# A change to a kernel

A Trainium2 kernel in Tile. Each change is traced through the code before it is run; then its result is given, and at the end why.

## The inputs

The reference program's inputs, by name, type and shape:

~~~text
x: float32 [64, 32, 256]
ctx_512: float32 [64, 257, 128]
L0_xattn_Wq: float32 [256, 1024]
L0_xattn_Wk: float32 [128, 1024]
L0_xattn_Wv: float32 [128, 1024]
L0_xattn_Wo: float32 [1024, 256]
L0_xattn_bo: float32 [256]
L0_attn_Wq: float32 [256, 256]
L0_attn_bq: float32 [256]
L0_attn_Wk: float32 [256, 256]
L0_attn_bk: float32 [256]
L0_attn_Wv: float32 [256, 256]
L0_attn_bv: float32 [256]
L0_attn_Wo: float32 [256, 256]
L0_attn_bo: float32 [256]
L0_attn_nrope_freq: float32 [1]
L0_ffn_Wr: float32 [8, 256]
L0_ffn_br: float32 [8]
L0_ffn_Wl1: float32 [8, 256, 1024]
L0_ffn_bl1: float32 [8, 1024]
L0_ffn_Wl2: float32 [8, 512, 256]
L0_ffn_bl2: float32 [8, 256]
L0_ffn_biases_N: float32 [8]
~~~

## The kernel

This version passes the check below.

~~~python
import math
from contextlib import ExitStack
import concourse.bass as bass
import concourse.tile as tile
from concourse import mybir
from concourse.masks import make_identity
from concourse._compat import with_exitstack
FP = mybir.dt.float32
U32 = mybir.dt.uint32
AF = mybir.ActivationFunctionType
ALU = mybir.AluOpType
AX = mybir.AxisListType
PSUM = bass.MemoryType.PSUM
P = 128
D = 256
TOK = 2048
NT = TOK // P
SEQ = 32
NB = 64
KVD = 128
M = 257
MC = 2
ML = MC * P
XH = 16
HD = 64
AH = 4
NE = 8
HID = 512
CAP = TOK
RW = D + NE + 1
NBK = (2 * TOK) // P + NE - 1
W1LEN = 2 * 2 * HID + 8
W2LEN = 4 * D
WBUF = 3
EPS = 1e-5
BASE = 10000.0
MIN_L = 1.0 - 17 / 100.0
SDT_L = (BASE - MIN_L * BASE) * 2.0
ANGLE = 2.0 * math.pi / (SEQ - 1)
QK_SCALE = HD**-0.5
@with_exitstack
def block_kernel(
    ctx: ExitStack,
    tc: tile.TileContext,
    x: bass.AP,
    ctx_t: bass.AP,
    ctx_a: bass.AP,
    ctx_last: bass.AP,
    xwq_t: bass.AP,
    xwk_t: bass.AP,
    xwv_t: bass.AP,
    xwo: bass.AP,
    xbo: bass.AP,
    awqkv: bass.AP,
    abqkv: bass.AP,
    awo: bass.AP,
    abo: bass.AP,
    freq: bass.AP,
    wr_t: bass.AP,
    br: bass.AP,
    bias_n: bass.AP,
    wall1: bass.AP,
    wall2: bass.AP,
    b2: bass.AP,
    out: bass.AP,
):
    nc = tc.nc
    SP = mybir.EngineType.SP
    ctx.enter_context(tc.manual_schedule(engines={SP}))
    const = ctx.enter_context(tc.tile_pool(name="const", bufs=1))
    ps = ctx.enter_context(tc.tile_pool(name="ps", bufs=3, space=PSUM))
    copies = [0]
    def evacuate(dst, src):
        copies[0] += 1
        if copies[0] % 2:
            nc.vector.tensor_copy(dst, src)
        else:
            nc.scalar.copy(dst, src)
    ident = const.tile([P, P], FP, name="ident")
    make_identity(nc, ident)
    minus_half = const.tile([P, 1], FP, name="minus_half")
    nc.gpsimd.memset(minus_half, -0.5)
    zero = const.tile([P, 1], FP, name="zero")
    nc.gpsimd.memset(zero, 0.0)
    half_pi = const.tile([P, 1], FP, name="half_pi")
    nc.gpsimd.memset(half_pi, math.pi / 2)
    expert_id = const.tile([P, NE], FP, name="expert_id")
    nc.gpsimd.iota(
        expert_id, [[1, NE]], base=0, channel_multiplier=0, allow_small_or_imprecise_dtypes=True
    )
    def load(dst, src):
        nc.sync.dma_start(out=dst, in_=src)
    xs = [const.tile([P, D], FP, name=f"x{t}") for t in range(NT)]
    xbo_bc = const.tile([P, D], FP, name="xbo_bc")
    w_qk = const.tile([P, XH, 2, KVD], FP, name="w_qk")
    w_vo = const.tile([P, XH, D], FP, name="w_vo")
    attn = ExitStack()
    kvp = attn.enter_context(tc.tile_pool(name="kv", bufs=2))
    def load_context(t):
        kvT = kvp.tile([P, 4, M], FP, tag="kvT", name=f"kvT{t}")
        kvA = kvp.tile([P, 4, MC, KVD], FP, tag="kvA", name=f"kvA{t}")
        load(kvT, ctx_t[:, 4 * t : 4 * t + 4, :])
        load(kvA, ctx_a[:, 4 * t : 4 * t + 4, :, :])
        return kvT, kvA
    setup = ExitStack()
    raw = setup.enter_context(tc.tile_pool(name="raw", bufs=1))
    xwq_sb = raw.tile([P, XH // 2, D], FP, name="xwq_sb")
    xwk_sb = raw.tile([P, XH // 2, KVD], FP, name="xwk_sb")
    xwv_sb = raw.tile([P, XH // 2, KVD], FP, name="xwv_sb")
    xwo_sb = raw.tile([P, XH // 2, D], FP, name="xwo_sb")
    load(xwq_sb, xwq_t.rearrange("(c p) k -> p c k", p=P))
    load(xwk_sb, xwk_t.rearrange("(c p) k -> p c k", p=P))
    for t in range(2):
        load(xs[t], x[t * P : (t + 1) * P, :])
    load(xwv_sb, xwv_t.rearrange("(c p) k -> p c k", p=P))
    load(xwo_sb, xwo.rearrange("(c p) k -> p c k", p=P))
    context0 = load_context(0)
    last_sb = const.tile([P, NB], FP, name="last_sb")
    load(last_sb, ctx_last)
    load(xbo_bc, xbo.partition_broadcast(P))
    for h in range(XH):
        c, r = h // 2, (h % 2) * HD
        pq = ps.tile([P, 2, KVD], FP, tag="s", name=f"pq{h}")
        for k in range(2):
            nc.tensor.matmul(
                pq[:, k, :],
                xwq_sb[r : r + HD, c, k * P : (k + 1) * P],
                xwk_sb[r : r + HD, c, :],
                start=True,
                stop=True,
            )
        if h % 2:
            nc.vector.tensor_scalar_mul(w_qk[:, h, :, :], pq, QK_SCALE)
        else:
            nc.scalar.mul(w_qk[:, h, :, :], pq, QK_SCALE)
    for h in range(XH):
        c, r = h // 2, (h % 2) * HD
        pv = ps.tile([P, D], FP, tag="t", name=f"pv{h}")
        nc.tensor.matmul(
            pv, xwv_sb[r : r + HD, c, :], xwo_sb[r : r + HD, c, :], start=True, stop=True
        )
        evacuate(w_vo[:, h, :], pv)
    u_last = tc.dram_tile([4, NB * 4, D], FP, name="u_last")
    u_sb = raw.tile([P, XH // 2, D], FP, name="u_sb")
    for c in range(XH // 2):
        pu = ps.tile([P, D], FP, tag="t", name=f"pu{c}")
        for r in range(2):
            nc.tensor.matmul(
                pu[r * NB : (r + 1) * NB, :], last_sb, w_vo[:, 2 * c + r, :],
                start=True, stop=True,
            )
        evacuate(u_sb[:, c, :], pu)
    for h4 in range(4):
        r = h4 % 2 * NB
        load(
            u_last[h4].rearrange("(s g) d -> s g d", g=4),
            u_sb[r : r + NB, :, :].rearrange("p (g i) d -> p g i d", i=2)[:, :, h4 // 2, :],
        )
    setup.close()
    awqkv_sb = const.tile([P, 2, 3 * D], FP, name="awqkv_sb")
    awo_sb = const.tile([P, 2, D], FP, name="awo_sb")
    abqkv_bc = const.tile([P, 3 * D], FP, name="abqkv_bc")
    abo_bc = const.tile([P, D], FP, name="abo_bc")
    wr_sb = const.tile([P, 2, NE], FP, name="wr_sb")
    br_bc = const.tile([P, NE], FP, name="br_bc")
    bn_bc = const.tile([P, NE], FP, name="bn_bc")
    b2_sb = const.tile([NE, D], FP, name="b2_sb")
    base = const.tile([P, 1], FP, name="base")
    load(base, freq.partition_broadcast(P))
    load(awqkv_sb, awqkv.rearrange("(c p) k -> p c k", p=P))
    load(abqkv_bc, abqkv.partition_broadcast(P))
    load(awo_sb, awo.rearrange("(c p) k -> p c k", p=P))
    load(abo_bc, abo.partition_broadcast(P))
    load(wr_sb, wr_t.rearrange("(c p) k -> p c k", p=P))
    load(br_bc, br.partition_broadcast(P))
    load(bn_bc, bias_n.partition_broadcast(P))
    load(b2_sb, b2)
    cos = const.tile([P, 1, 16], FP, name="cos")
    sin = const.tile([P, 1, 16], FP, name="sin")
    with tc.tile_pool(name="rope", bufs=1) as rp:
        pos = rp.tile([P, 1], FP, name="pos")
        for s in range(P // SEQ):
            nc.gpsimd.iota(
                pos[s * SEQ : (s + 1) * SEQ, :],
                [[0, 1]],
                base=0,
                channel_multiplier=1,
                allow_small_or_imprecise_dtypes=True,
            )
        expo = rp.tile([P, 16], FP, name="expo")
        nc.gpsimd.iota(
            expo, [[-1, 16]], base=0, channel_multiplier=0, allow_small_or_imprecise_dtypes=True
        )
        expo16 = rp.tile([P, 16], FP, name="expo16")
        nc.vector.tensor_scalar(expo16, expo, 1.0 / 16.0, None, ALU.mult)
        sig = rp.tile([P, 1], FP, name="sig")
        nc.scalar.activation(sig, base, AF.Sigmoid, bias=zero)
        base2 = rp.tile([P, 1], FP, name="base2")
        nc.vector.tensor_scalar(base2, sig, SDT_L, MIN_L * BASE, ALU.mult, ALU.add)
        base16 = rp.tile([P, 16], FP, name="base16")
        nc.vector.tensor_copy(base16, base2.to_broadcast([P, 16]))
        inv_freq = rp.tile([P, 16], FP, name="inv_freq")
        nc.gpsimd.tensor_tensor(inv_freq, base16, expo16, ALU.pow)
        ang = rp.tile([P, 16], FP, name="ang")
        nc.vector.tensor_scalar(ang, inv_freq, pos, ANGLE, ALU.mult, ALU.mult)
        s4 = rp.tile([P, 16], FP, name="s4")
        c4 = rp.tile([P, 16], FP, name="c4")
        nc.scalar.activation(s4, ang, AF.Sin, bias=zero, scale=0.25)
        nc.scalar.activation(c4, ang, AF.Sin, bias=half_pi, scale=-0.25)
        s2 = rp.tile([P, 16], FP, name="s2")
        c2 = rp.tile([P, 16], FP, name="c2")
        nc.vector.scalar_tensor_tensor(s2, s4, 2.0, c4, ALU.mult, ALU.mult)
        nc.vector.tensor_mul(c2, s4, s4)
        nc.vector.tensor_scalar(c2, c2, -2.0, 1.0, ALU.mult, ALU.add)
        nc.vector.scalar_tensor_tensor(sin[:, 0, :], s2, 2.0, c2, ALU.mult, ALU.mult)
        nc.vector.tensor_mul(s4, s2, s2)
        nc.vector.tensor_scalar(cos[:, 0, :], s4, -2.0, 1.0, ALU.mult, ALU.add)
    routed = tc.dram_tile([NE * CAP, RW], FP, name="routed")
    diag = [const.tile([P, AH, P], FP, name=f"diag{i}") for i in range(2)]
    for d in diag:
        nc.gpsimd.memset(d, 0.0)
    u_ring = [const.tile([P, D], FP, name=f"u{i}") for i in range(3)]
    p_last = [
        [const.tile([P, 32], FP, name=f"p_last{i}_{b}") for b in range(4)] for i in range(2)
    ]
    for u in u_ring:
        nc.gpsimd.memset(u, 0.0)
    for ring in p_last:
        for p in ring:
            nc.gpsimd.memset(p, 0.0)
    def iota(shape, pattern, base, by_partition, name):
        it = const.tile([P] + shape, FP, name=name)
        nc.gpsimd.iota(
            it,
            pattern,
            base=base,
            channel_multiplier=by_partition,
            allow_small_or_imprecise_dtypes=True,
        )
        return it
    ones = const.tile([P, P], FP, name="ones")
    nc.gpsimd.memset(ones, 1.0)
    before = iota([P], [[1, P]], 0, -1, "before")
    nc.vector.tensor_scalar(before, before, 0.0, None, ALU.is_gt)
    region = iota([1, NE], [[0, 1], [CAP, NE]], 0, 0, "region")
    expert_id2 = iota([2, NE], [[0, 2], [1, NE]], 0, 0, "expert_id2")
    upto = iota([NE, NE], [[1, NE], [-1, NE]], 0, 0, "upto")
    nc.vector.tensor_scalar(upto, upto, 0.0, None, ALU.is_ge)
    blk = iota([NBK, NE], [[1, NBK], [0, NE]], 0, 0, "blk")
    blk_expert = iota([NBK, NE], [[0, NBK], [1, NE]], 0, 0, "blk_expert")
    blk1 = iota([NBK, 1], [[1, NBK], [0, 1]], 0, 0, "blk1")
    row = iota([1], [[0, 1]], 0, 1, "row")
    minus_spare = iota([1], [[0, 1]], -TOK, -1, "minus_spare")
    token = iota([NT], [[P, NT]], 0, 1, "token")
    seen = const.tile([P, NE], FP, name="seen")
    nc.gpsimd.memset(seen, 0.0)
    none = const.tile([P, 1, RW], FP, name="none")
    nc.gpsimd.memset(none, 0.0)
    load(out[TOK : TOK + P, :], none[:, 0, :D])
    with attn:
        qp = attn.enter_context(tc.tile_pool(name="q", bufs=3))
        pp = attn.enter_context(tc.tile_pool(name="p", bufs=3))
        ptp = attn.enter_context(tc.tile_pool(name="pt", bufs=2))
        wk = attn.enter_context(tc.tile_pool(name="wk", bufs=2))
        sm = attn.enter_context(tc.tile_pool(name="sm", bufs=4))
        def normed(t, name, xn=None):
            st = sm.tile([P, 6], FP, tag="st", name=f"st{name}{t}")
            mv = sm.tile([P, 2], FP, tag="mv", name=f"mv{name}{t}")
            nc.vector.bn_stats(st, xs[t])
            nc.vector.bn_aggr(mv, st)
            ve = sm.tile([P, 1], FP, tag="ve", name=f"ve{name}{t}")
            nc.vector.tensor_scalar(ve, mv[:, 1:2], EPS, None, ALU.add)
            rstd = sm.tile([P, 1], FP, tag="rstd", name=f"rstd{name}{t}")
            nc.gpsimd.tensor_tensor(rstd, ve, minus_half, ALU.pow)
            if xn is None:
                xn = wk.tile([P, D], FP, tag="xn", name=f"xn{name}{t}")
            nc.vector.tensor_scalar(xn, xs[t], mv[:, 0:1], rstd, ALU.subtract, ALU.mult)
            return xn
        def transposed(dst, src, n, name):
            pt = ps.tile([P, n, P], FP, tag="t", name=f"tr{name}")
            for k in range(n):
                nc.tensor.transpose(pt[:, k, :], src[:, k * P : (k + 1) * P], ident)
            evacuate(dst, pt)
        def load_last(t):
            for h4 in range(4):
                load(
                    u_ring[t % 3][h4 * 32 : h4 * 32 + 16, :],
                    u_last[h4, 16 * t : 16 * t + 16, :],
                )
        queries = {}
        def cross_queries(c):
            xqT = wk.tile([P, 2, 2 * P], FP, tag="xqT", name=f"xqT{c}")
            for j in range(2):
                t = 2 * c + j
                xn = normed(t, "q")
                transposed(xqT[:, :, j * P : (j + 1) * P], xn, 2, f"q{t}")
            qs = [qp.tile([P, 4, XH, SEQ], FP, tag="q", name=f"q{2 * c + j}") for j in range(2)]
            for j in range(2):
                queries[2 * c + j] = qs[j]
            yield
            for h in range(XH):
                pq = ps.tile([P, 2 * P], FP, tag="a", bufs=2, name=f"pq{c}_{h}")
                for k in range(2):
                    nc.tensor.matmul(
                        pq, w_qk[:, h, k, :], xqT[:, k, :], start=(k == 0), stop=(k == 1)
                    )
                for j in range(2):
                    evacuate(
                        qs[j][:, :, h, :],
                        pq[:, j * P : (j + 1) * P].rearrange("p (b n) -> p b n", n=SEQ),
                    )
                if h % 2:
                    yield
        def cross_probs(t, b, kvT):
            qb = queries[t][:, b, :, :].rearrange("p h n -> p (h n)")
            sums = sm.tile([P, 4], FP, tag="sums", name=f"sums{t}_{b}")
            pr = pp.tile([P, 4, M], FP, tag="pr", name=f"pr{t}_{b}")
            for g in range(4):
                s = ps.tile([P, M], FP, tag="s", name=f"s{t}_{b}_{g}")
                nc.tensor.matmul(
                    s, qb[:, g * P : (g + 1) * P], kvT[:, b, :], start=True, stop=True
                )
                nmx = sm.tile([P, 1], FP, tag="nmx", name=f"nmx{t}_{b}_{g}")
                nc.vector.tensor_reduce(nmx, s, AX.X, ALU.max, negate=True)
                nc.scalar.activation(
                    pr[:, g, :], s, AF.Exp, bias=nmx, accum_out=sums[:, g : g + 1]
                )
            inv = sm.tile([P, 4], FP, tag="inv", name=f"inv{t}_{b}")
            nc.vector.reciprocal(inv, sums)
            for g in range(4):
                nc.vector.tensor_scalar(
                    pr[:, g, :ML], pr[:, g, :ML], inv[:, g : g + 1], None, ALU.mult
                )
            last = p_last[t % 2][b]
            nc.vector.tensor_tensor(last[:, 4 * b : 4 * b + 4], pr[:, :, ML], inv, ALU.mult)
            return pr
        def probs_transposed(t, b, pr, lastT):
            pts = []
            for j in range(MC):
                tp = ps.tile([P, 4 * P], FP, tag="t", name=f"tp{t}_{b}_{j}")
                for g in range(4):
                    nc.tensor.transpose(
                        tp[:, g * P : (g + 1) * P], pr[:, g, j * P : (j + 1) * P], ident
                    )
                pt = ptp.tile([P, 4 * P], FP, tag=f"pt{j}", name=f"pt{t}_{b}_{j}")
                if j == 0:
                    nc.vector.tensor_copy(pt, tp)
                else:
                    nc.scalar.copy(pt, tp)
                pts.append(pt)
            nc.vector.transpose(lastT[:, b, :], p_last[t % 2][b])
            return pts
        def cross_mix(t, b, pts, kvA, cT):
            pa = ps.tile([P, 4 * P], FP, tag="a", bufs=2, name=f"pa{t}_{b}")
            for j in range(MC):
                nc.tensor.matmul(
                    pa, kvA[:, b, j, :], pts[j], start=(j == 0), stop=(j == MC - 1)
                )
            nc.vector.tensor_copy(cT[:, :, b, :], pa.rearrange("p (h n) -> p h n", n=SEQ))
        def cross_output(t, cT, lastT, ut):
            xb = wk.tile([P, D], FP, tag="xb", name=f"xb{t}")
            nc.gpsimd.tensor_tensor(xb, xs[t], xbo_bc, ALU.add)
            po = ps.tile([P, D], FP, tag="a", bufs=2, name=f"po{t}")
            for h in range(XH):
                nc.tensor.matmul(
                    po,
                    cT[:, h, :, :].rearrange("p b n -> p (b n)"),
                    w_vo[:, h, :],
                    start=(h == 0),
                    stop=False,
                )
            nc.tensor.matmul(
                po, lastT.rearrange("p b n -> p (b n)"), ut, start=False, stop=True
            )
            nc.vector.tensor_tensor(xs[t], po, xb, ALU.add)
        def self_attention(t):
            xn = normed(t, "s")
            xaT = wk.tile([P, 2, P], FP, tag="xaT", name=f"xaT{t}")
            transposed(xaT, xn, 2, f"s{t}")
            yield
            qkv = wk.tile([P, 3 * D], FP, tag="qkv", name=f"qkv{t}")
            for lo, hi in ((0, 512), (512, 768)):
                pq = ps.tile([P, hi - lo], FP, tag="a", bufs=2, name=f"pqkv{t}_{lo}")
                for k in range(2):
                    nc.tensor.matmul(
                        pq, xaT[:, k, :], awqkv_sb[:, k, lo:hi], start=(k == 0), stop=(k == 1)
                    )
                nc.vector.tensor_tensor(qkv[:, lo:hi], pq, abqkv_bc[:, lo:hi], ALU.add)
            heads = qkv[:, : 2 * D].rearrange("p (h d) -> p h d", d=HD)
            x1, x2 = heads[:, :, 32:48], heads[:, :, 48:64]
            cb, sb = cos.to_broadcast([P, 2 * AH, 16]), sin.to_broadcast([P, 2 * AH, 16])
            x1s = wk.tile([P, 2 * AH, 16], FP, tag="x1s", name=f"x1s{t}")
            x2s = wk.tile([P, 2 * AH, 16], FP, tag="x2s", name=f"x2s{t}")
            nc.vector.tensor_tensor(x1s, x1, sb, ALU.mult)
            nc.vector.tensor_tensor(x2s, x2, sb, ALU.mult)
            nc.vector.tensor_tensor(x1, x1, cb, ALU.mult)
            nc.vector.tensor_tensor(x2, x2, cb, ALU.mult)
            nc.vector.tensor_tensor(x1, x1, x2s, ALU.subtract)
            nc.vector.tensor_tensor(x2, x2, x1s, ALU.add)
            yield
            qkT = wk.tile([P, 4, P], FP, tag="qkT", name=f"qkT{t}")
            transposed(qkT, qkv, 4, f"qk{t}")
            yield
            sc = wk.tile([P, 2, 2, SEQ], FP, tag="sc", name=f"sc{t}")
            mx = sm.tile([P, 2, 2, 1], FP, tag="amx", name=f"amx{t}")
            for par in range(2):
                pss = ps.tile([P, 2, SEQ], FP, tag="s", name=f"pss{t}_{par}")
                r = par * HD
                for hh in range(2):
                    for b in range(4):
                        nc.tensor.matmul(
                            pss[b * SEQ : (b + 1) * SEQ, hh, :],
                            qkT[r : r + HD, hh, b * SEQ : (b + 1) * SEQ],
                            qkT[r : r + HD, 2 + hh, b * SEQ : (b + 1) * SEQ],
                            start=True,
                            stop=True,
                        )
                nc.vector.tensor_reduce(mx[:, par, :, :], pss, AX.X, ALU.max)
                nc.vector.tensor_tensor(
                    sc[:, par, :, :],
                    pss,
                    mx[:, par, :, :].to_broadcast([P, 2, SEQ]),
                    ALU.subtract,
                )
            scf = sc.rearrange("p a h s -> p (a h) s")
            pr = wk.tile([P, AH, SEQ], FP, tag="apr", name=f"apr{t}")
            nc.scalar.activation(pr, scf, AF.Exp, bias=zero, scale=QK_SCALE)
            sums = sm.tile([P, AH, 1], FP, tag="asums", name=f"asums{t}")
            nc.vector.tensor_reduce(sums, pr, AX.X, ALU.add)
            inv = sm.tile([P, AH, 1], FP, tag="ainv", name=f"ainv{t}")
            nc.vector.reciprocal(inv, sums)
            nc.vector.tensor_tensor(pr, pr, inv.to_broadcast([P, AH, SEQ]), ALU.mult)
            dg = diag[t % 2]
            for b in range(4):
                r = slice(b * SEQ, (b + 1) * SEQ)
                nc.vector.transpose(dg[r, :, r], pr[r, :, :])
            yield
            pot = ps.tile([P, 2, P], FP, tag="a", bufs=2, name=f"pot{t}")
            for h in range(AH):
                par, hh = h % 2, h // 2
                nc.tensor.matmul(
                    pot[par * HD : (par + 1) * HD, hh, :],
                    qkv[:, 2 * D + h * HD : 2 * D + (h + 1) * HD],
                    dg[:, par * 2 + hh, :],
                    start=True,
                    stop=True,
                )
            oT = wk.tile([P, 2, P], FP, tag="oT", name=f"oT{t}")
            evacuate(oT, pot)
            yield
            xb = wk.tile([P, D], FP, tag="xb", name=f"axb{t}")
            nc.gpsimd.tensor_tensor(xb, xs[t], abo_bc, ALU.add)
            po = ps.tile([P, D], FP, tag="a", bufs=2, name=f"apo{t}")
            for k in range(2):
                nc.tensor.matmul(po, oT[:, k, :], awo_sb[:, k, :], start=(k == 0), stop=(k == 1))
            nc.vector.tensor_tensor(xs[t], po, xb, ALU.add)
        def route(t):
            xr = wk.tile([P, RW], FP, tag="xr", name=f"xr{t}")
            normed(t, "r", xr[:, 0:D])
            nc.gpsimd.tensor_copy(xr[:, RW - 1 : RW], token[:, t : t + 1])
            xT = wk.tile([P, 2, P], FP, tag="xrT", name=f"xrT{t}")
            transposed(xT, xr, 2, f"r{t}")
            yield
            pr = ps.tile([P, NE], FP, tag="s", name=f"pr{t}")
            for k in range(2):
                nc.tensor.matmul(pr, xT[:, k, :], wr_sb[:, k, :], start=(k == 0), stop=(k == 1))
            sc = sm.tile([P, NE], FP, tag="rsc", name=f"rsc{t}")
            nc.vector.tensor_tensor(sc, pr, br_bc, ALU.add)
            sel = sm.tile([P, NE], FP, tag="rsel", name=f"rsel{t}")
            nc.vector.tensor_tensor(sel, sc, bn_bc, ALU.add)
            top = sm.tile([P, 8], FP, tag="rtop", name=f"rtop{t}")
            nc.vector.max(top, sel)
            idx = sm.tile([P, 8], U32, tag="ridx", name=f"ridx{t}")
            nc.vector.max_index(idx, top, sel)
            idf = sm.tile([P, 2, 1], FP, tag="ridf", name=f"ridf{t}")
            nc.vector.tensor_copy(idf[:, :, 0], idx[:, 0:2])
            two = sm.tile([P, 2, NE], FP, tag="rtwo", name=f"rtwo{t}")
            nc.vector.tensor_tensor(
                two, expert_id2, idf.to_broadcast([P, 2, NE]), ALU.is_equal
            )
            both = sm.tile([P, NE], FP, tag="rboth", name=f"rboth{t}")
            nc.vector.tensor_tensor(both, two[:, 0, :], two[:, 1, :], ALU.add)
            nmx = sm.tile([P, 1], FP, tag="rnmx", name=f"rnmx{t}")
            nc.vector.tensor_reduce(nmx, sc, AX.X, ALU.max, negate=True)
            ex = sm.tile([P, NE], FP, tag="rex", name=f"rex{t}")
            nc.scalar.activation(ex, sc, AF.Exp, bias=nmx)
            nc.vector.tensor_tensor(ex, ex, both, ALU.mult)
            tot = sm.tile([P, 1], FP, tag="rtot", name=f"rtot{t}")
            nc.vector.tensor_reduce(tot, ex, AX.X, ALU.add)
            inv = sm.tile([P, 1], FP, tag="rinv", name=f"rinv{t}")
            nc.vector.reciprocal(inv, tot)
            ew = xr[:, D : D + NE]
            nc.vector.tensor_scalar(ew, ex, inv, None, ALU.mult)
            yield
            pk = ps.tile([P, NE], FP, tag="s", name=f"pk{t}")
            nc.tensor.matmul(pk, before, both, start=True, stop=False)
            nc.tensor.matmul(pk, ones, seen, start=False, stop=True)
            at = sm.tile([P, 1, NE], FP, tag="rat", name=f"rat{t}")
            nc.vector.tensor_tensor(at[:, 0, :], pk, region[:, 0, :], ALU.add)
            nc.vector.tensor_tensor(seen, seen, both, ALU.add)
            nc.vector.tensor_tensor(two, two, at.to_broadcast([P, 2, NE]), ALU.mult)
            slot = sm.tile([P, 2], FP, tag="rslot", name=f"rslot{t}")
            nc.vector.tensor_reduce(slot, two, AX.X, ALU.add)
            slots = sm.tile([P, 2], U32, tag="rslots", name=f"rslots{t}")
            nc.vector.tensor_copy(slots, slot)
            for k in range(2):
                nc.gpsimd.indirect_dma_start(
                    out=routed[:, :],
                    out_offset=bass.IndirectOffsetOnAxis(ap=slots[:, k : k + 1], axis=0),
                    in_=xr,
                    in_offset=None,
                )
            pw = ps.tile([NE, P], FP, tag="t", name=f"pw{t}")
            nc.tensor.transpose(pw, ew, ident)
            ewT = sm.tile([NE, P], FP, tag="rewT", bufs=2, name=f"rewT{t}")
            nc.vector.tensor_copy(ewT, pw)
            yield
            pb = ps.tile([P, D], FP, tag="a", bufs=2, name=f"pb{t}")
            nc.tensor.matmul(pb, ewT, b2_sb, start=True, stop=True)
            nc.vector.tensor_tensor(xs[t], pb, xs[t], ALU.add)
            nc.sync.dma_start(out=out[t * P : (t + 1) * P, :], in_=xs[t])
        def rest(t, cT, lastT, ut):
            cross_output(t, cT, lastT, ut)
            yield
            yield from self_attention(t)
            yield
            yield from route(t)
        kvs = {0: context0}
        for _ in cross_queries(0):
            pass
        seqs = [(t, b) for t in range(NT) for b in range(4)]
        probs = cross_probs(0, 0, kvs[0][0])
        behind, ahead = iter(()), iter(())
        for n, (t, b) in enumerate(seqs):
            if b == 0:
                cT = wk.tile([P, XH, 4, SEQ], FP, tag="cT", name=f"cT{t}")
                lastT = wk.tile([P, 4, SEQ], FP, tag="lastT", name=f"lastT{t}")
                if t + 1 < NT:
                    kvs[t + 1] = load_context(t + 1)
                if t % 2 == 0 and t + 2 < NT:
                    for j in (t + 2, t + 3):
                        load(xs[j], x[j * P : (j + 1) * P, :])
                if t % 2 == 1 and t + 1 < NT:
                    ahead = cross_queries((t + 1) // 2)
            if b == 2:
                load_last(t)
            if b == 3:
                for _ in ahead:
                    pass
            if n < NE:
                load(
                    routed[n * CAP : (n + 1) * CAP, :].rearrange("(p r) c -> p r c", p=P),
                    none.to_broadcast([P, CAP // P, RW]),
                )
            now = probs
            if n + 1 < len(seqs):
                t1, b1 = seqs[n + 1]
                probs = cross_probs(t1, b1, kvs[t1][0])
            next(behind, None)
            next(ahead, None)
            pts = probs_transposed(t, b, now, lastT)
            next(behind, None)
            next(ahead, None)
            cross_mix(t, b, pts, kvs[t][1], cT)
            next(behind, None)
            next(ahead, None)
            if b == 3:
                for _ in behind:
                    pass
                behind = rest(t, cT, lastT, u_ring[t % 3])
        for _ in behind:
            pass
    with ExitStack() as ffn:
        tb = ffn.enter_context(tc.tile_pool(name="tb", bufs=1))
        xp = ffn.enter_context(tc.tile_pool(name="xp", bufs=5))
        gp = ffn.enter_context(tc.tile_pool(name="gp", bufs=2))
        def small(shape, name, dt=FP):
            return tb.tile([P] + shape, dt, name=name)
        def over_blocks(op, a, b, name):
            by = small([NBK, NE], name + "_by")
            nc.vector.tensor_tensor(by, a, b, op)
            total = small([NBK, 1], name)
            nc.vector.tensor_reduce(total, by, AX.X, ALU.add)
            return by, total
        pc = ps.tile([P, NE], FP, tag="s", name="pc")
        nc.tensor.matmul(pc, ones, seen, start=True, stop=True)
        count = small([1, NE], "count")
        nc.vector.tensor_copy(count[:, 0, :], pc)
        rounded = small([NE], "rounded", U32)
        nc.vector.tensor_scalar(rounded, count[:, 0, :], float(P - 1), None, ALU.add)
        whole = small([NE], "whole", U32)
        nc.vector.tensor_scalar(whole, rounded, 7, None, ALU.logical_shift_right)
        nb = small([1, NE], "nb")
        nc.vector.tensor_copy(nb[:, 0, :], whole)
        nbs = small([NE, NE], "nbs")
        nc.vector.tensor_tensor(nbs, upto, nb.to_broadcast([P, NE, NE]), ALU.mult)
        last = small([1, NE], "last")
        nc.vector.tensor_reduce(last[:, 0, :], nbs, AX.X, ALU.add)
        wide = [P, NBK, NE]
        past, eb = over_blocks(ALU.is_ge, blk, last.to_broadcast(wide), "eb")
        _, begin = over_blocks(ALU.mult, past, nb.to_broadcast(wide), "begin")
        mine = small([NBK, NE], "mine")
        nc.vector.tensor_tensor(mine, blk_expert, eb.to_broadcast(wide), ALU.is_equal)
        _, many = over_blocks(ALU.mult, mine, count.to_broadcast(wide), "many")
        ebf, beginf, manyf, blkf = (a[:, :, 0] for a in (eb, begin, many, blk1))
        place = small([NBK], "place")
        nc.vector.tensor_tensor(place, blkf, beginf, ALU.subtract)
        nc.vector.tensor_scalar(place, place, float(P), row, ALU.mult, ALU.add)
        valid = small([NBK], "valid")
        nc.vector.tensor_tensor(valid, place, manyf, ALU.is_lt)
        spare = small([NBK], "spare")
        nc.vector.tensor_scalar(spare, valid, 1.0, minus_spare, ALU.subtract, ALU.mult)
        meta = small([3, NBK], "meta", U32)
        top = small([NBK], "top")
        nc.vector.tensor_tensor(top, blkf, beginf, ALU.subtract)
        nc.vector.tensor_scalar(top, top, float(P), None, ALU.mult)
        nc.vector.scalar_tensor_tensor(top, ebf, float(CAP), top, ALU.mult, ALU.add)
        nc.vector.tensor_scalar(meta[:, 0, :], top, float(NE * CAP - P), None, ALU.min)
        nc.vector.tensor_scalar(meta[:, 1, :], ebf, float(NE - 1), None, ALU.min)
        other = small([NBK], "other")
        nc.vector.tensor_tensor(other[:, WBUF:], ebf[:, WBUF:], ebf[:, :-WBUF], ALU.not_equal)
        nc.gpsimd.memset(other[:, :WBUF], 1.0)
        nc.vector.scalar_tensor_tensor(
            meta[:, 2, :], ebf, float(NE), other, ALU.is_lt, ALU.mult
        )
        w1buf = [tb.tile([P, W1LEN], FP, name=f"w1buf{i}") for i in range(WBUF)]
        w2buf = [tb.tile([P, W2LEN], FP, name=f"w2buf{i}") for i in range(WBUF)]
        def number(k, b, most):
            return nc.values_load(
                meta[0:1, k, b : b + 1],
                engines=[SP],
                min_val=0,
                max_val=most,
                skip_runtime_bounds_check_because="formed from counts that bound it",
            )
        def weights(dst, src, b, e, fresh):
            nc.sync.dma_start(
                out=dst[b % WBUF],
                in_=src[bass.ds(e * P, P), :],
                cond=fresh > 0,
            )
        def gathered(b):
            xg = xp.tile([P, RW], FP, tag="xg", name=f"xg{b}")
            nc.sync.dma_start(
                out=xg, in_=routed[bass.ds(number(0, b, NE * CAP - P), P), :]
            )
            return xg
        def prepared(b, xg):
            pt = ps.tile([P, 2, P], FP, tag="a", bufs=2, name=f"pxT{b}")
            for k in range(2):
                nc.tensor.transpose(pt[:, k, :], xg[:, k * P : (k + 1) * P], ident)
            xT = xp.tile([P, 2, P], FP, tag="bxT", name=f"bxT{b}")
            nc.scalar.copy(xT, pt)
            gates = xp.tile([P, NE], FP, tag="gates", name=f"gates{b}")
            nc.vector.tensor_tensor(gates, xg[:, D : D + NE], mine[:, b, :], ALU.mult)
            gate = xp.tile([P, 1], FP, tag="gate", name=f"gate{b}")
            nc.vector.tensor_reduce(gate, gates, AX.X, ALU.add)
            to = xp.tile([P, 1], U32, tag="to", name=f"to{b}")
            nc.vector.tensor_tensor(to, xg[:, RW - 1 : RW], spare[:, b : b + 1], ALU.add)
            return xT, gate, to
        B1 = 4 * HID
        def hidden(b, xT):
            w = w1buf[b % WBUF]
            pa = ps.tile([P, 4, P], FP, tag="s", name=f"pa{b}")
            pb = ps.tile([P, 4, P], FP, tag="t", name=f"pb{b}")
            for half, dst in enumerate((pa, pb)):
                for j in range(4):
                    for k in range(2):
                        lo = k * 2 * HID + (half * 4 + j) * P
                        nc.tensor.matmul(
                            dst[:, j, :], w[:, lo : lo + P], xT[:, k, :],
                            start=(k == 0), stop=(k == 1),
                        )
            sa = gp.tile([P, 4, P], FP, tag="sa", name=f"sa{b}")
            g = gp.tile([P, 4, P], FP, tag="g", name=f"g{b}")
            for j in range(4):
                nc.scalar.activation(
                    sa[:, j, :], pa[:, j, :], AF.Silu, bias=w[:, B1 + j : B1 + j + 1]
                )
            for j in range(4):
                nc.vector.scalar_tensor_tensor(
                    g[:, j, :], pb[:, j, :], w[:, B1 + 4 + j : B1 + 5 + j], sa[:, j, :],
                    ALU.add, ALU.mult,
                )
            return g
        def combined(b, g, gate, to):
            w = w2buf[b % WBUF]
            py = ps.tile([P, D], FP, tag="a", bufs=2, name=f"py{b}")
            for j in range(4):
                nc.tensor.matmul(
                    py, g[:, j, :], w[:, j * D : (j + 1) * D],
                    start=(j == 0), stop=(j == 3),
                )
            y = gp.tile([P, D], FP, tag="y", name=f"y{b}")
            nc.vector.tensor_scalar(y, py, gate, None, ALU.mult)
            nc.gpsimd.indirect_dma_start(
                out=out[:, :],
                out_offset=bass.IndirectOffsetOnAxis(ap=to[:, 0:1], axis=0),
                in_=y,
                in_offset=None,
                compute_op=ALU.add,
            )
        ready, gs, xgs, experts = {}, {}, {}, {}
        with tc.manual_schedule(engines={mybir.EngineType.PE}):
            for b in range(-2, NBK + 3):
                if b + 2 < NBK:
                    xgs[b + 2] = gathered(b + 2)
                if 0 <= b < NBK:
                    experts[b] = number(1, b, NE - 1), number(2, b, 1)
                    weights(w1buf, wall1, b, *experts[b])
                if 0 <= b - 1 < NBK:
                    ready[b - 1] = prepared(b - 1, xgs.pop(b - 1))
                if 0 <= b - 2 < NBK:
                    gs[b - 2] = hidden(b - 2, ready[b - 2][0])
                if 0 <= b - 3 < NBK:
                    _, gate, to = ready.pop(b - 3)
                    combined(b - 3, gs.pop(b - 3), gate, to)
                if 0 <= b < NBK:
                    weights(w2buf, wall2, b, *experts.pop(b))
def kernel(**inputs):
    import numpy as np
    import concourse.bacc as bacc
    from concourse.bass_utils import run_bass_kernel_spmd
    a = {k: np.asarray(v) for k, v in inputs.items()}
    ctx512 = a["ctx_512"]
    def by_row(name, n):
        w = a[f"L0_ffn_{name}"].reshape(NE, n, P, -1)
        return w.transpose(0, 2, 1, 3).reshape(NE * P, -1)
    laid = {
        "x": a["x"].reshape(TOK, D),
        "ctx_t": ctx512.transpose(2, 0, 1),
        "ctx_a": ctx512[:, :ML].reshape(NB, MC, P, KVD).transpose(2, 0, 1, 3),
        "ctx_last": ctx512[:, ML].T,
        "xwq_t": a["L0_xattn_Wq"].T,
        "xwk_t": a["L0_xattn_Wk"].T,
        "xwv_t": a["L0_xattn_Wv"].T,
        "xwo": a["L0_xattn_Wo"],
        "xbo": a["L0_xattn_bo"],
        "awqkv": np.concatenate([a[f"L0_attn_W{n}"] for n in "qkv"], axis=1),
        "abqkv": np.concatenate([a[f"L0_attn_b{n}"] for n in "qkv"]),
        "awo": a["L0_attn_Wo"],
        "abo": a["L0_attn_bo"],
        "freq": a["L0_attn_nrope_freq"],
        "wr_t": a["L0_ffn_Wr"].T,
        "br": a["L0_ffn_br"],
        "bias_n": a["L0_ffn_biases_N"],
        "wall1": np.concatenate([by_row("Wl1", 2), by_row("bl1", 8)], axis=1),
        "wall2": by_row("Wl2", 4),
        "b2": a["L0_ffn_bl2"],
    }
    nc = bacc.Bacc("TRN2", target_bir_lowering=False, num_devices=1)
    arrays, args = {}, []
    for name, v in laid.items():
        v = np.ascontiguousarray(v)
        arrays[f"in_{name}"] = v
        args.append(
            nc.dram_tensor(
                f"in_{name}", v.shape, mybir.dt.from_np(v.dtype), kind="ExternalInput"
            ).ap()
        )
    args.append(nc.dram_tensor("out_x", (TOK + P, D), FP, kind="ExternalOutput").ap())
    with tile.TileContext(nc) as tc:
        block_kernel(tc, *args)
    r = run_bass_kernel_spmd(nc, [arrays], core_ids=[0])
    return r.results[0]["out_x"][:TOK].reshape(NB, SEQ, D)
~~~

## The check

Each version is built for the chip and then run in the instruction-level simulator with its race detector on. The run must end, and the outputs must be finite and agree with the reference within bounds. A version can fail by a data race, a semaphore race, a deadlock, NaN or inf, wrong values, a read of memory that it has not written, or a refusal by the build. The simulator fills memory that was never written with NaN and refuses most reads of bytes that still belong to an earlier tile. Tile gives a tile its slot at its first write; tiles of one tag take their slots in the order in which the code first writes them, while other ready work may be reordered; a deadlock over slots is found when the kernel is built. The race detector takes semaphore waits and drains, with what follows from them, as order. Queue order serves between TensorE's matmuls and transposes, except in the row-tile case below; on another engine it does not order a compute instruction's write after an earlier compute instruction's read, whatever the distance. It also counts as data races, when nothing orders them, two engines on one PSUM bank and 32-partition quadrant, reads included; two matmuls from different row tiles of one tiling mode into one bank and quadrant; and two Pool instructions in which different Q7 cores both read or both write the same 16 partitions, the cores being counted from each operand's start partition. A wait on an engine's compute instruction covers its earlier compute instructions. Most reads of SBUF or PSUM bytes last written under another tensor's name are refused, padding included.

## Change 1, to the kernel above

~~~diff
--- before.py
+++ after.py
@@ -215,7 +215,7 @@
         nc.vector.scalar_tensor_tensor(sin[:, 0, :], s2, 2.0, c2, ALU.mult, ALU.mult)
         nc.vector.tensor_mul(s4, s2, s2)
         nc.vector.tensor_scalar(cos[:, 0, :], s4, -2.0, 1.0, ALU.mult, ALU.add)
-    routed = tc.dram_tile([NE * CAP, RW], FP, name="routed")
+    routed = tc.dram_tile([NE * CAP, RW], U32, name="routed")
     diag = [const.tile([P, AH, P], FP, name=f"diag{i}") for i in range(2)]
     for d in diag:
         nc.gpsimd.memset(d, 0.0)
@@ -507,7 +507,7 @@
                 nc.gpsimd.indirect_dma_start(
                     out=routed[:, :],
                     out_offset=bass.IndirectOffsetOnAxis(ap=slots[:, k : k + 1], axis=0),
-                    in_=xr,
+                    in_=xr.bitcast(U32),
                     in_offset=None,
                 )
             pw = ps.tile([NE, P], FP, tag="t", name=f"pw{t}")
@@ -547,11 +547,6 @@
             if b == 3:
                 for _ in ahead:
                     pass
-            if n < NE:
-                load(
-                    routed[n * CAP : (n + 1) * CAP, :].rearrange("(p r) c -> p r c", p=P),
-                    none.to_broadcast([P, CAP // P, RW]),
-                )
             now = probs
             if n + 1 < len(seqs):
                 t1, b1 = seqs[n + 1]
@@ -642,7 +637,7 @@
         def gathered(b):
             xg = xp.tile([P, RW], FP, tag="xg", name=f"xg{b}")
             nc.sync.dma_start(
-                out=xg, in_=routed[bass.ds(number(0, b, NE * CAP - P), P), :]
+                out=xg.bitcast(U32), in_=routed[bass.ds(number(0, b, NE * CAP - P), P), :]
             )
             return xg
         def prepared(b, xg):
~~~

### Trace

1. The diff, hunk by hunk.
- Hunk 1: the DRAM tile `routed`, `[NE * CAP, RW]` = [16384, 265], goes from FP to U32. Elements stay 4 bytes wide.
- Hunk 2: the scatter in `route` reads `xr.bitcast(U32)`; tag `xr`, destination `routed`.
- Hunk 3: the eight zero-fill DMAs (n = 0..7) from `none` into `routed[n*2048:(n+1)*2048]` are removed.
- Hunk 4: the load in `gathered` writes `xg.bitcast(U32)`; tag `xg`, source `routed`.

2. Are the operands legal? The Trainium skill, "DMA: Bandwidth & Descriptors", says a cast during DMA is possible only from GpSimd. The load in `gathered` is on `nc.sync`, and both sides are now U32, so nothing casts. The scatter is U32 on both sides too. A row is 265 × 4 = 1060 bytes in either view, so alignment and tile names are unchanged.

3. Which orders go with the removed block? The fills were write-after-write predecessors of the scatters and read-after-write predecessors of the loads. The scatters still declare `out=routed[:, :]` and the loads still read `routed`, so Tile keeps the scatter-to-load and scatter-to-scatter edges. `none` keeps its memset and its one reader, `load(out[TOK : TOK + P, :], none[:, 0, :D])`. No ordering is lost.

4. Who writes `routed` now? Only the scatters. The slot is `pk + region`, that is e × 2048 plus the rank of the token among those routed to e. Expert e therefore has rows e×2048 to e×2048 + count_e − 1 written, and the counts add up to 2 × 2048 = 4096 of 16384 rows. Every other row is never written.

5. Which rows are read? `NBK` = 4096/128 + 8 − 1 = 39 blocks, each loading 128 rows from `meta[:, 0, b]` = min(eb × 2048 + (b − begin) × 128, 16256). Take count_0 = 500, so nb_0 = (500 + 127) >> 7 = 4.
- b = 0 and b = 1 read rows 0..127 and 128..255, all written.
- b = 3 reads rows 384..511, of which 500..511 are unwritten.
- The nb sum is at most 39. If it is below 39, b = 38 has eb = 8 and top ≥ 16384, which is clamped to 16256. Rows 16256..16383 are written only if count_7 exceeds 1920.
- If the sum equals 39, the blocks offer 4992 rows against 4096 written ones.

Can every block be fully written? In the first case that needs count_7 = 2048 and all other counts multiples of 128, which this router is not expected to produce. Some load meets unwritten rows.

6. Is that load itself refused? The check says never-written memory is filled with NaN, and that the refused reads are of bytes belonging to another tile or name. These rows belong to no earlier tile in the printed code. The load moves the bytes as U32, where no pattern is NaN, so the fill reaches `xg` as raw bits. The Trainium skill does not say which bit pattern a U32 DRAM tile is filled with; the check's statement of a NaN fill is taken as it stands.

7. First use as FP. `prepared` runs `nc.tensor.transpose(pt[:, k, :], xg[:, k * P : (k + 1) * P], ident)` on the FP view. For b = 3 in the example, partitions 116..127 of `xg` hold NaN, so columns 116..127 of `pt` and `xT` hold NaN. `gates` = `xg[:, D : D + NE]` × `mine[:, b, :]` is NaN even where `mine` is 0, so `gate` is NaN. In `hidden`, those columns of `pa`, `pb`, `sa` and `g` become NaN, and in `combined` those partitions of `py` and `y` do. With the fill, these rows had gate 0 and added 0.

8. Does `spare` contain the damage? `to` = `xg[:, RW - 1 : RW]` + `spare[:, b : b + 1]`. For an invalid row, spare = (0 − 1) × (−2048 − p) = 2048 + p, which relies on the token column being 0. That column is now NaN, so the sum is NaN and is converted to U32. The Trainium skill does not say what that conversion yields. An index of 0 would add NaN into token row 0 of `out`; a large index would run out of bounds. Either event comes after the transpose of step 7.

9. Weighing. The build has no new cause to refuse, and steps 2 and 3 find no race. Reading unwritten rows is effectively certain on every schedule. The load carries them as integers, and the first FP instruction on `xg` then turns up NaN, ahead of any bad index. A refusal of the load as an unwritten read ranks second, and a stray index third. The forecast is failure by NaN on the way.

Verdict before the run: it produces NaN or inf (chance of passing: 7 in 100).

### Result

The version read memory that it had not written, or went out of bounds.

~~~text
RuntimeError: Attempt to read data for DRAM tensor routed_326 accessed memory that's partially uninitialized
~~~

## Trying a fix

Step 5 found these unwritten rows: `routed_326` is evidently `routed`, and "partially uninitialized" fits a block mixing scattered and unwritten rows; step 6 wrongly let the load pass. The repair must zero each expert's padding and the clamp block, without restoring the whole fill.

~~~diff
--- before.py
+++ after.py
@@ -27,5 +27,5 @@
 NE = 8
 HID = 512
-CAP = TOK
+CAP = TOK + P
 RW = D + NE + 1
 NBK = (2 * TOK) // P + NE - 1
@@ -258,4 +258,5 @@
     nc.gpsimd.memset(none, 0.0)
     load(out[TOK : TOK + P, :], none[:, 0, :D])
+    load(routed[NE * CAP - P : NE * CAP, :], none.bitcast(U32)[:, 0, :])
     with attn:
         qp = attn.enter_context(tc.tile_pool(name="q", bufs=3))
@@ -582,4 +583,15 @@
         count = small([1, NE], "count")
         nc.vector.tensor_copy(count[:, 0, :], pc)
+        pads = small([NE], "pads", U32)
+        nc.vector.scalar_tensor_tensor(
+            pads, count[:, 0, :], row, region[:, 0, :], ALU.add, ALU.add
+        )
+        for e in range(NE):
+            nc.gpsimd.indirect_dma_start(
+                out=routed[:, :],
+                out_offset=bass.IndirectOffsetOnAxis(ap=pads[:, e : e + 1], axis=0),
+                in_=none.bitcast(U32)[:, 0, :],
+                in_offset=None,
+            )
         rounded = small([NE], "rounded", U32)
         nc.vector.tensor_scalar(rounded, count[:, 0, :], float(P - 1), None, ALU.add)
~~~

Each expert gets 128 zero rows from its count on, which cover its last block. `CAP` = 2176 keeps them inside its region even at count 2048. Surplus blocks clamp to rows 17280..17407, zeroed early. Tile orders the eight scatters before the loads through `routed`. The new risks are the bitcast slice of `none` and a load check that covers more than the 128 addressed rows; both look small. Chance of passing: 84 in 100.

The patched version passed the check.

The run confirms that the patched program reads no unwritten row and passes; it was not run on a chip. The patch cures the fault and keeps the U32 view. It gives up part of the saving: 9 × 128 rows are still zeroed, `routed` grows to 17408 rows, and every load in `gathered` also waits for the eight padding scatters. No run tested the static fill and the scatters apart.

## Why change 1 failed

The check decides: a DMA load of rows that the program has not written, from a DRAM tile such as `routed`, fails the version, a U32 view included. Before the change, the eight fills gave all 16384 rows a value before the scatters overwrote 4096 of them.

By the code, a chip would be exposed too (not run): `to` adds `spare` to a stale token column, and the accumulating scatter into the 2176 rows of `out` follows that index.

The trace in hindsight. The forecast was wrong about the failure: it named NaN, and the run stopped at the unwritten read. Steps 4 and 5 hold; 39 blocks, 4992 rows, 16256 and 1920 recount correctly. Step 6 is false: "the fill reaches `xg` as raw bits"; the read is refused, and the check lists a read of unwritten memory as a failure. Step 9 is false in "turns up NaN, ahead of any bad index" as the first event; the refusal that it ranked second came first. Steps 7 and 8 rested on that guess and were never reached. In the patched version the token column of each padding row is 0 again, so `to` is 2048 + p, as `spare` requires.

To carry over. When a change drops the fill of a DRAM buffer that a scatter writes in part and fixed-size windows read back, compare each window's rows with the written count, the last and surplus blocks included. An integer view does not make the read of unwritten rows pass.
